# A change to a kernel

A Trainium2 kernel in Tile for eight cores. Each change is traced through the code before it is run; then its result is given, and at the end why.

## The inputs

From the reference program:

~~~python
kernel_name = 'mk_adaln_d1_jaxref_r8_2824ef'
~~~

The reference program's inputs, by name, type and shape, before any split over the cores:

~~~text
L0_attn_x: bfloat16 [1, 2048, 128]
L0_attn_Wq: bfloat16 [128, 128]
L0_attn_bq: bfloat16 [128]
L0_attn_Wk: bfloat16 [128, 128]
L0_attn_bk: bfloat16 [128]
L0_attn_Wv: bfloat16 [128, 128]
L0_attn_bv: bfloat16 [128]
L0_attn_Wo: bfloat16 [128, 128]
L0_attn_bo: bfloat16 [128]
L0_attn_Wpk: bfloat16 [128, 128]
L0_attn_bpk: bfloat16 [128]
L0_attn_Wpq: bfloat16 [128, 128]
L0_attn_bpq: bfloat16 [128]
L0_attn_rel_emb: bfloat16 [128, 128]
L0_ffn_q_nw: bfloat16 [255, 128]
L0_ffn_q_nb: bfloat16 [255]
L0_ffn_q_w1: bfloat16 [256, 128, 16]
L0_ffn_q_b1: bfloat16 [256, 16]
L0_ffn_q_w2: bfloat16 [256, 16, 128]
L0_ffn_q_b2: bfloat16 [256, 128]
L0_ffn_k_nw: bfloat16 [255, 128]
L0_ffn_k_nb: bfloat16 [255]
L0_ffn_k_w1: bfloat16 [256, 128, 16]
L0_ffn_k_b1: bfloat16 [256, 16]
L0_ffn_k_w2: bfloat16 [256, 16, 128]
L0_ffn_k_b2: bfloat16 [256, 128]
L0_ffn_v_nw: bfloat16 [255, 128]
L0_ffn_v_nb: bfloat16 [255]
L0_ffn_v_w1: bfloat16 [256, 128, 16]
L0_ffn_v_b1: bfloat16 [256, 16]
L0_ffn_v_w2: bfloat16 [256, 16, 128]
L0_ffn_v_b2: bfloat16 [256, 128]
L0_ffn_f_nw: bfloat16 [255, 128]
L0_ffn_f_nb: bfloat16 [255]
L0_ffn_f_w1: bfloat16 [256, 128, 16]
L0_ffn_f_b1: bfloat16 [256, 16]
L0_ffn_f_w2: bfloat16 [256, 16, 128]
L0_ffn_f_b2: bfloat16 [256, 128]
L0_c: bfloat16 [1, 128]
L0_wmod: bfloat16 [128, 768]
~~~

## The kernel

This version passes the check below. Parts that the changes do not touch are left out, as marked.

~~~python
import math
import ml_dtypes
import numpy as np
import concourse.bass as bass
from concourse import mybir
from concourse.kernels.custom_comms import mesh
BF = mybir.dt.bfloat16
F32 = mybir.dt.float32
AF = mybir.ActivationFunctionType
ALU = mybir.AluOpType
AX = mybir.AxisListType
GROUPS = [list(range(8))]
T, D, NH, DK, SPAN = 2048, 128, 16, 8, 64
SC1 = 1.0 / math.sqrt(DK * 3)
SC2 = 1.0 / math.sqrt(D)
BIG = float(2.0**100)
TREES = ("q", "k", "v", "f")
KROWS = 11
# ... lines 19 to 23 left out
def _consts():
# ... lines 25 to 29 left out
    for leaf in range(256):
        node, rights = 0, 0
        for lev in range(7, -1, -1):
            b = (leaf >> lev) & 1
            a[node, leaf] = 1.0 if b else -1.0
            rights += b
            node = 2 * node + 1 + b
# ... lines 37 to 45 stand in the diff
        for d in range(8):
            sel[(g // 2) * 8 + d, 0, 32 * g + d] = 1
    for h in range(2):
        for q in range(128):
            sel[h * 8 + q // 16, 1 + h, q] = 1
            for hf in range(2):
                sel[h * 8 + hf * 4 + q // 32, 3 + 2 * h + hf, q] = 1
# ... lines 53 to 60 left out
    c["mcol"] = np.stack([r == 8, r == 9, r == 10, (r == 8) | (r == 9), np.where(p < 64, 0.0, -1.0)], 1)
    return c
def kernel(tc, ins, outs):
    nc = tc.nc
    I = {k[3:]: v[:] for k, v in ins.items()}
# ... lines 66 to 72 stand in the diff
        width += cn[n].shape[1]
    cdram = nc.inline_tensor(np.concatenate([cn[n].astype(np.float32) for n in names], 1).astype(ml_dtypes.bfloat16), name="kconst")
    with (
        tc.sbuf_pool(name="keep", bufs=1) as K,
        tc.sbuf_pool(name="work", bufs=2) as W,
        tc.psum_pool(name="ps_s", bufs=2) as PS,
        tc.psum_pool(name="ps_pv", bufs=1) as PP,
        tc.psum_pool(name="ps_w", bufs=3) as PW,
    ):
        def pw(name="w", dt=F32, n=512):
# ... lines 83 to 147 stand in the diff
        nc.vector.reciprocal(out=sg[:, 2:3], in_=sg[:, 1:2])
        nc.vector.tensor_tensor(out=sg[:, 3:4], in0=sg[:, 2:3], in1=cc[:], op=ALU.mult)
        cs = K.tile([128, 2, 128], BF, name="cs")
        nc.vector.tensor_copy(out=cs[:, 0, :], in_=sg[:, 3:4].to_broadcast([128, 128]))
        nc.vector.tensor_tensor(out=cs[:, 1, :], in0=sg[:, 3:4].to_broadcast([128, 128]), in1=cs[:, 0, :], op=ALU.subtract)
        mcp = pw("mcp")
        for j in range(2):
            for i in range(2):
                nc.tensor.matmul(mcp[:, j : j + 1], lhsT=wm[:, 128 * j : 128 * j + 128], rhs=cs[:, i, 0:1], start=(i == 0 and j == 0), stop=(i == 1), skip_group_check=True)
# ... lines 157 to 182 stand in the diff
            sb = K.tile([128, rows], BF, name=name)
            nc.vector.tensor_copy(out=sb[:], in_=ps[:, 0:rows])
            return sb
# ... lines 186 to 199 stand in the diff
            nc.vector.memset(wF[n][:], 0.0)
            nc.vector.tensor_copy(
                out=wF[n][:].rearrange("p (h r e) -> p h r e", h=2, r=2)[:, :, :, 0:8],
                in_=w80t[:, 16 * i : 16 * i + 16].rearrange("p (h e) -> p h e", h=2).unsqueeze(2).to_broadcast([128, 2, 2, 8]),
            )
        wX = K.tile([128, 2, 8, 16], BF, name="wX")
        nc.vector.tensor_copy(out=wX[:].rearrange("p h d r -> p (h d) r"), in_=w80t[:, 0:16].unsqueeze(2).to_broadcast([128, 16, 16]))
# ... lines 207 to 211 left out
        bl = K.tile([128, 7, 4], F32, name="bl")
# ... lines 213 to 246 left out
        bQ = K.tile([128, 3], F32, name="bQ")
        nc.vector.tensor_tensor(out=bQ[:, 0:1], in0=bqF, in1=bpqF, op=ALU.add)
        nc.vector.tensor_scalar(out=bQ[:, 1:3], in0=PQs[:], scalar1=bqF, scalar2=m89, op0=ALU.add, op1=ALU.add)
        PR = K.tile([16, 2, 384], BF, name="PR")
        tps = pw("tps")
        nc.tensor.matmul(tps[0:16, 0:128], lhsT=w80t[:, 48:64], rhs=relt[:], start=True, stop=True, skip_group_check=True)
        nc.tensor.matmul(tps[0:16, 128:256], lhsT=w80t[:, 64:80], rhs=reltr[:], start=False, stop=True, skip_group_check=True)
        for j, (lo, o) in enumerate(((127, 0), (128, 128))):
            nc.vector.tensor_copy(out=PR[:, j, lo : lo + 128], in_=tps[0:16, o : o + 128])
# ... lines 256 to 285 stand in the diff
            for n in range(4):
                nc.tensor.transpose(ps[:, 128 * n : 128 * n + 128], xh[:, 4 * b + n, :], C["ident"])
            nc.scalar.activation(out=hT[:, 512 * b : 512 * b + 512], in_=ps[:, 0:512], func=AF.Identity, scale=mcol[:, 1:2], bias=mcol[:, 0:1])
        KFt = K.tile([128, 3, 2048], BF, name="KFt", tag="sh3")
        KF = [KFt[:, v, :] for v in range(3)]
        QF = [K.tile([128, 2, 512], BF, name=f"QF{v}") for v in range(3)]
        X1 = K.tile([128, 2, 2048], BF, name="X1", tag="sh4")
        Y = K.tile([128, 4, 2048], BF, name="Y", tag="sh5")
        V = K.tile([128, 16, 2, 9], BF, name="V")
        for ch in range(2):
            ps = pw("qp")
            for g in range(4):
                c0 = ch * 1024 + (g % 2) * 512
                nc.tensor.matmul(ps[32 * g : 32 * g + 32, :], lhsT=wF["q"][:, 32 * g : 32 * g + 32], rhs=hT[:, c0 : c0 + 512], start=True, stop=True, tile_position=(0, 32 * g))
            for v in (2, 1, 0):
                nc.scalar.activation(out=QF[v][:, ch, :], in_=ps[:], func=AF.Identity, bias=bQ[:, v : v + 1])
        for b in range(4):
            sl = slice(512 * b, 512 * b + 512)
            ps = pw("kp")
            nc.tensor.matmul(ps[:], lhsT=wF["k"][:], rhs=hT[:, sl], start=True, stop=True)
            nc.vector.tensor_scalar(out=KF[2][:, sl], in0=ps[:], scalar1=bK[:, 2:3], scalar2=None, op0=ALU.add)
            nc.scalar.activation(out=KF[1][:, sl], in_=ps[:], func=AF.Identity, bias=bK[:, 1:2])
            nc.vector.tensor_scalar(out=KF[0][:, sl], in0=ps[:], scalar1=bK[:, 0:1], scalar2=None, op0=ALU.add)
        vps = pw("vp")
        for n in range(16):
            nc.tensor.matmul(vps[:, 16 * n : 16 * n + 16], lhsT=hT[:, 128 * n : 128 * n + 128], rhs=w80t[:, 32:48], start=(n == 0), stop=True, skip_group_check=True)
        nc.vector.memset(V[:], 1.0)
        for h in range(2):
            nc.vector.tensor_tensor(
                out=V[:, :, h, 0:8],
                in0=vps[:, 0:256].rearrange("p (n e) -> p n e", e=16)[:, :, 8 * h : 8 * h + 8],
                in1=bvb[:, 8 * h : 8 * h + 8].unsqueeze(1).to_broadcast([128, 16, 8]),
                op=ALU.add,
            )
        for b in range(4):
            sl = slice(512 * b, 512 * b + 512)
# ... lines 322 to 332 stand in the diff
                g, lo = 2 * h + sub, qc + 512 * sub
                hi = lo + 512
                segs = [(2, lo, min(hi, k0 - 64)), (0, max(lo, k0 - 64), min(hi, k0 + 192)), (1, max(lo, k0 + 192), hi)]
                segs = [x for x in segs if x[1] < x[2]]
                a0, a1 = max(lo, k0 - 64), min(hi, k0 + 192)
                near = a0 < a1
                for i, (v, a, b) in enumerate(segs):
                    nc.tensor.matmul(
                        s[:, a - qc : b - qc],
                        lhsT=KF[v][32 * g : 32 * g + KROWS, k0 : k0 + 128],
                        rhs=QF[v][32 * g : 32 * g + KROWS, ch, a - lo : b - lo],
                        start=(i == 0), stop=not near, tile_position=(32 * g, 0), skip_group_check=True,
                    )
                if not near:
                    continue
                for q in range(a0, a1, 16):
                    o = 240 - (q - k0 + 64)
                    nc.tensor.matmul(s[:, q - qc : q - qc + 16], lhsT=SX[:, h, o : o + 128], rhs=X1[:, h, q : q + 16], start=False, stop=False, skip_group_check=True)
                for hf in range(2):
                    for a in range(4):
                        o = 96 - 32 * a + (a0 - k0 + 64)
                        nc.tensor.matmul(
                            s[32 * a : 32 * a + 32, a0 - qc : a1 - qc],
                            lhsT=Y[:, 2 * h + hf, k0 + 32 * a : k0 + 32 * a + 32],
# ... lines 357 to 372 stand in the diff
            nc.vector.tensor_tensor(
                out=cx[:].rearrange("p a (b c) -> p (a b) c", c=8), in0=pv[:, :, :, 0:8].rearrange("p a b c -> p (a b) c"),
# ... lines 375 to 394 stand in the diff
        nc.vector.memset(ones[:], 1.0)
        def routing(t, xT, n):
            lg = pw("lg")
            for hf in range(2):
                o = lg[:, hf * n : hf * n + n]
# ... lines 400 to 408 stand in the diff
                for q in range(q0, q0 + per):
                    for hf in range(2):
# ... lines 411 to 417 stand in the diff
            first = True
            for c0 in range(0, 32, per):
                hp = pw("hp")
                for c in range(c0, c0 + per):
                    o = hp[:, (c - c0) * n : (c - c0) * n + n]
                    nc.tensor.matmul(o, lhsT=W1[t][:, 8 * c : 8 * c + 8, :].rearrange("p a b -> p (a b)"), rhs=xT[:, 0, :], start=(c == c0), stop=False, skip_group_check=True)
                    nc.tensor.matmul(o, lhsT=TB[t][:, c // 8, 8 * (c % 8) : 8 * (c % 8) + 8, :].rearrange("p a b -> p (a b)"), rhs=M[:, c // 8, :], start=False, stop=True, skip_group_check=True)
                gt = W.tile([128, per, n], BF, name="gt", bufs=3, tag="gt")
                act(gt[:].rearrange("p a b -> p (a b)"), hp[:], c0 // per)
                for c in range(c0, c0 + per):
                    if tok_major:
                        for j in range(n // 128):
                            nc.tensor.matmul(acc[:, 128 * j : 128 * j + 128], lhsT=gt[:, c - c0, 128 * j : 128 * j + 128], rhs=W2[t][:, c, :], start=(first and j == 0), stop=False, skip_group_check=True)
# ... lines 431 to 443 stand in the diff
            if k % 2 == 0:
                nc.scalar.activation(out=o, in_=i, func=AF.Relu)
            else:
                relu_dve(o, i, k)
        def gelu(o, i, k):
# ... lines 449 to 453 left out
        def token_stage(ch, got, relu):
            cps = pw("cps", BF, 1024)
            nc.tensor.transpose(cps[:, 0:128], got[:].rearrange("p a b -> p (a b)"), C["ident"])
            cT = W.tile([128, 128], BF, name="cT")
            nc.vector.tensor_copy(out=cT[:], in_=cps[:, 0:128])
            op = pw("op")
            nc.tensor.matmul(op[:, 0:128], lhsT=cT[:], rhs=wot[:], start=True, stop=True)
# ... lines 461 to 466 stand in the diff
            nc.vector.bn_aggr(out=s2[:, 0:2], in_=s6[:])
            rstd_small(s2[:, 3:4], s2[:, 1:2], s2[:, 2:3])
            h2 = W.tile([128, 128], F32, name="h2")
            nc.vector.tensor_scalar(out=h2[:], in0=xx, scalar1=s2[:, 0:1], scalar2=s2[:, 3:4], op0=ALU.subtract, op1=ALU.mult)
            nc.vector.tensor_tensor(out=h2[:], in0=h2[:], in1=mb[:, 2, :], op=ALU.mult)
            nc.vector.tensor_tensor(out=h2[:], in0=h2[:], in1=mb[:, 1, :], op=ALU.add)
            u6 = W.tile([128, 6], F32, name="u6")
            u2 = W.tile([128, 5], F32, name="u2")
            nc.vector.bn_stats(out=u6[:], in_=h2[:])
            nc.vector.bn_aggr(out=u2[:, 0:2], in_=u6[:])
            nc.vector.tensor_scalar(out=u2[:, 1:2], in0=u2[:, 1:2], scalar1=128.0 / 127.0, scalar2=1e-18, op0=ALU.mult, op1=ALU.max)
            nc.scalar.activation(out=u2[:, 2:3], in_=u2[:, 1:2], func=AF.Ln)
# ... lines 479 to 498 stand in the diff
            sp = []
            for c in range(2):
                s = PS.tile([128, 1024], F32, tag="s", name="s2p")
                for j in range(2):
                    nc.tensor.matmul(s[:, 512 * j : 512 * j + 512], lhsT=qT[:, t, :], rhs=every[c][:, 4 * j : 4 * j + 4, 0:128], start=True, stop=True)
                nc.vector.tensor_reduce(out=mx[:, c : c + 1], in_=s[:], axis=AX.X, op=ALU.max)
                sp.append(s)
            nc.vector.tensor_tensor(out=mx[:, 2:3], in0=mx[:, 0:1], in1=mx[:, 1:2], op=ALU.max)
            nc.vector.tensor_scalar(out=mx[:, 3:4], in0=mx[:, 2:3], scalar1=-SC2, scalar2=None, op0=ALU.mult)
            ls = W.tile([128, 4], F32, name="ls")
            yp = pw("yp2")
            for c in range(2):
                p2 = W.tile([128, 1024], BF, name="p2", tag="p", bufs=3)
                nc.scalar.activation(out=p2[:], in_=sp[c][:], func=AF.Exp, scale=SC2, bias=mx[:, 3:4], accum_out=ls[:, c : c + 1])
# ... lines 513 to 519 stand in the diff
            nc.vector.tensor_tensor(out=ls[:, 2:3], in0=ls[:, 0:1], in1=ls[:, 1:2], op=ALU.add)
# ... lines 521 to 527 stand in the diff
        ob = K.tile([128, 256], BF, name="ob")
        nc.vector.tensor_tensor(out=ob[:], in0=ot[:].rearrange("p a b -> p (a b)"), in1=x1[:].rearrange("p a b -> p (a b)"), op=ALU.add)
        oe = K.tile([128, 8, 256], BF, name="oe", tag="sh2")
        mesh.tile_mesh_allgather_device(tc, oe[:], ob[:], "R p f -> S p R f", replica_groups=GROUPS)
        for c in range(2):
            nc.sync.dma_start(out=out[0][1024 * c : 1024 * c + 1024].rearrange("(r p) d -> p r d", p=128), in_=oe[:, :, 128 * c : 128 * c + 128])
~~~

## The check

Each version is built for the chip and then run in the instruction-level simulator with its race detector on. The run must end, and the outputs must be finite and agree with the reference within bounds. A version can fail by a data race, a semaphore race, a deadlock, NaN or inf, wrong values, a read of memory that it has not written, or a refusal by the build. The simulator fills memory that was never written with NaN and refuses most reads of bytes that still belong to an earlier tile. Tile gives a tile its slot at its first write; tiles of one tag take their slots in the order in which the code first writes them, while other ready work may be reordered; a deadlock over slots is found when the kernel is built.

## Change 1, to the kernel above

~~~diff
--- before.py
+++ after.py
@@ -37,9 +37,8 @@
         a[255, leaf] = -rights
     a = a.reshape(2, 128, 4, 64).transpose(1, 0, 2, 3)
     c["path"] = np.concatenate([a, a], axis=3).reshape(128, 1024)
-    t = np.arange(512)
-    c["mx"] = (t[None] % 16 == 15 - p[:, None] % 16)
-    c["my"] = (t[None] % 32 == 31 - p[:, None] % 32)
+    c["mx"] = np.arange(16)[None] == 15 - p[:, None] % 16
+    c["my"] = np.arange(32)[None] == 31 - p[:, None] % 32
     c["i64"] = np.arange(64)[None] == p[:, None] % 64
     sel = np.zeros((16, 7, 128))
     for g in range(4):
@@ -66,7 +65,7 @@
     out = outs[0][:]
     nc.scalar.preload_act_table_set("natural_log_exp_and_others")
     cn = _consts()
-    names = list(cn)
+    names = [n for n in cn if n != "path"] + ["path"]
     offs, width = {}, 0
     for n in names:
         offs[n] = (width, cn[n].shape[1])
@@ -83,65 +82,49 @@
             return PW.tile([128, n], dt, tag="w", name=name)
         xt = K.tile([128, 16, 128], BF, name="xt", tag="sh0")
         xv = I["attn_x"][0].rearrange("(n p) d -> p n d", p=128)
+        early = offs["path"][0]
+        ct = K.tile([128, early], BF, name="ct")
+        C = {n: ct[:, o : o + w] for n, (o, w) in offs.items() if n != "path"}
+        path = K.tile([128, 1024], BF, name="path")
+        C["path"] = path[:]
         w80 = K.tile([80, 128], BF, name="w80")
-        for i, n in enumerate(("Wq", "Wk", "Wv", "Wpk", "Wpq")):
-            nc.scalar.dma_start(out=w80[16 * i : 16 * i + 16, :], in_=I["attn_" + n][:, :])
-        for i in range(2):
-            nc.sync.dma_start(out=xt[:, 8 * i : 8 * i + 8, :], in_=xv[:, 8 * i : 8 * i + 8, :])
-        ct = K.tile([128, width], BF, name="ct")
-        nc.scalar.dma_start(out=ct[:], in_=cdram[:, :])
-        C = {n: ct[:, o : o + w] for n, (o, w) in offs.items()}
         rel = K.tile([128, 128], BF, name="rel")
+        cc = K.tile([128, 1], BF, name="cc")
+        wm = K.tile([128, 768], BF, name="wm")
+        bcol = K.tile([16, 4], BF, name="bcol")
+        nc.sync.dma_start(out=xt[:, 0:8, :], in_=xv[:, 0:8, :])
+        nc.scalar.dma_start(out=cc[:], in_=I["c"].rearrange("a d -> d a"))
+        nc.sync.dma_start(out=xt[:, 8:16, :], in_=xv[:, 8:16, :])
+        nc.scalar.dma_start(out=ct[:], in_=cdram[:, 0:early])
+        for i, n in enumerate(("Wq", "Wk", "Wpk", "Wpq", "Wv")):
+            o = 16 * ("Wq", "Wk", "Wv", "Wpk", "Wpq").index(n)
+            nc.gpsimd.dma_start(out=w80[o : o + 16, :], in_=I["attn_" + n][:, :])
+        nc.scalar.dma_start(out=wm[:], in_=I["wmod"][:, :])
         nc.scalar.dma_start(out=rel[:], in_=I["attn_rel_emb"][:, :])
-        bcol = K.tile([16, 4], BF, name="bcol")
         for i, n in enumerate(("bq", "bk", "bpq")):
-            nc.scalar.dma_start(out=bcol[:, i : i + 1], in_=I["attn_" + n].unsqueeze(1))
+            nc.gpsimd.dma_start(out=bcol[:, i : i + 1], in_=I["attn_" + n].unsqueeze(1))
         bvb = K.tile([128, 16], BF, name="bvb")
         nc.scalar.dma_start(out=bvb[:], in_=I["attn_bv"].partition_broadcast(128))
-        bob = K.tile([128, 128], BF, name="bob")
-        nc.scalar.dma_start(out=bob[:], in_=I["attn_bo"].partition_broadcast(128))
-        cc = K.tile([128, 1], BF, name="cc")
-        nc.sync.dma_start(out=cc[:], in_=I["c"].rearrange("a d -> d a"))
-        wm = K.tile([128, 768], BF, name="wm")
-        nc.sync.dma_start(out=wm[:], in_=I["wmod"][:, :])
-        wo = K.tile([128, 128], BF, name="wo")
-        nc.sync.dma_start(out=wo[:], in_=I["attn_Wo"][:, :])
-        pid = nc.sync.partition_id()
-        xo = K.tile([128, 2, 128], BF, name="xo")
-        for ch in range(2):
-            nc.sync.dma_start(out=xo[:, ch, :], in_=I["attn_x"][0][bass.ds(pid * 128 + ch * 1024, 128), :])
-        nw, b1v, b2q, nbr, W1, W2 = {}, {}, {}, {}, {}, {}
-        for t in TREES:
-            nw[t] = K.tile([128, 2, 128], BF, name="nw" + t)
-            nc.vector.memset(nw[t][96:128, 1, :], 0.0)
-            nc.sync.dma_start(out=nw[t][:, 0, :], in_=I[f"ffn_{t}_nw"][0:128, :])
-            nc.sync.dma_start(out=nw[t][0:127, 1, :], in_=I[f"ffn_{t}_nw"][128:255, :])
-            nbr[t] = K.tile([1, 256], BF, name="nb" + t)
-            nc.vector.memset(nbr[t][:], 1.0)
-            nc.sync.dma_start(out=nbr[t][:, 0:255], in_=I[f"ffn_{t}_nb"].unsqueeze(0))
-            b1v[t] = K.tile([128, 4, 16], BF, name="b1" + t)
-            nc.vector.memset(b1v[t][64:128, :, :], BIG)
-            nc.sync.dma_start(out=b1v[t][0:64, :, :], in_=I[f"ffn_{t}_b1"].rearrange("(q r) l -> r q l", r=64))
-            b2q[t] = K.tile([128, 4, 128], BF, name="b2" + t)
-            nc.vector.memset(b2q[t][64:128, :, :], 0.0)
-            nc.sync.dma_start(out=b2q[t][0:64, :, :], in_=I[f"ffn_{t}_b2"].rearrange("(q r) d -> r q d", r=64))
-        def load_tree(t, tags=(None, None, None)):
-            W1[t] = K.tile([128, 256, 16], BF, name="W1" + t, tag=tags[0] or "W1" + t)
-            W2[t] = K.tile([128, 32, 128], BF, name="W2" + t, tag=tags[1] or "W2" + t)
-            for i in range(4):
-                nc.sync.dma_start(out=W1[t][:, 64 * i : 64 * i + 64, :], in_=I[f"ffn_{t}_w1"][64 * i : 64 * i + 64].rearrange("e d l -> d e l"))
-            nc.sync.dma_start(out=W2[t][:], in_=I[f"ffn_{t}_w2"].rearrange("e l d -> (e l) d").rearrange("(c p) d -> p c d", p=128))
-            TB[t] = K.tile([128, 4, 64, 16], BF, name="TB" + t, tag=tags[2] or "TB" + t)
-            for q in range(4):
-                nc.gpsimd.tensor_tensor(
-                    out=TB[t][:, q],
-                    in0=C["i64"].unsqueeze(2).to_broadcast([128, 64, 16]),
-                    in1=b1v[t][:, q, :].unsqueeze(1).to_broadcast([128, 64, 16]),
-                    op=ALU.mult,
-                )
-        TB = {}
-        for t in ("k", "v", "q"):
-            load_tree(t)
+        eps = K.tile([128, 1], F32, name="eps")
+        nc.vector.memset(eps[:], 1e-5)
+        st = K.tile([128, 16, 6], F32, name="st")
+        for n in range(16):
+            nc.vector.bn_stats(out=st[:, n, :], in_=xt[:, n, :])
+        ag = K.tile([128, 6, 16], F32, name="ag")
+        me, mo = st[:, :, 1], st[:, :, 4]
+        nc.vector.tensor_tensor(out=ag[:, 0, :], in0=me, in1=mo, op=ALU.add)
+        nc.vector.tensor_tensor(out=ag[:, 1, :], in0=me, in1=mo, op=ALU.subtract)
+        nc.vector.tensor_tensor(out=ag[:, 2, :], in0=st[:, :, 2], in1=st[:, :, 5], op=ALU.add)
+        nc.vector.tensor_tensor(out=ag[:, 1, :], in0=ag[:, 1, :], in1=ag[:, 1, :], op=ALU.mult)
+        nc.vector.tensor_scalar(out=ag[:, 2, :], in0=ag[:, 2, :], scalar1=1.0 / 128, scalar2=None, op0=ALU.mult)
+        nc.vector.scalar_tensor_tensor(out=ag[:, 3, :], in0=ag[:, 1, :], scalar=0.25, in1=ag[:, 2, :], op0=ALU.mult, op1=ALU.add)
+        nc.scalar.activation(out=ag[:, 4, :], in_=ag[:, 3, :], func=AF.Ln, bias=eps[:])
+        nc.scalar.activation(out=ag[:, 5, :], in_=ag[:, 4, :], func=AF.Exp, scale=-0.5)
+        nc.vector.tensor_scalar(out=ag[:, 0, :], in0=ag[:, 0, :], scalar1=0.5, scalar2=None, op0=ALU.mult)
+        xh = K.tile([128, 16, 128], BF, name="xh", tag="sh2")
+        for n in range(16):
+            eng = nc.gpsimd if n % 4 == 3 else nc.vector
+            eng.tensor_scalar(out=xh[:, n, :], in0=xt[:, n, :], scalar1=ag[:, 0, n : n + 1], scalar2=ag[:, 5, n : n + 1], op0=ALU.subtract, op1=ALU.mult)
         sg = K.tile([128, 4], F32, name="sg")
         nc.scalar.activation(out=sg[:, 0:1], in_=cc[:], func=AF.Exp, scale=-1.0)
         nc.vector.tensor_scalar(out=sg[:, 1:2], in0=sg[:, 0:1], scalar1=1.0, scalar2=None, op0=ALU.add)
@@ -157,26 +140,6 @@
         mcol = K.tile([128, 2], F32, name="mcol")
         nc.vector.tensor_copy(out=mcol[:, 0:1], in_=mcp[:, 0:1])
         nc.vector.tensor_scalar(out=mcol[:, 1:2], in0=mcp[:, 1:2], scalar1=1.0, scalar2=None, op0=ALU.add)
-        mb = K.tile([128, 4, 128], F32, name="mb")
-        mbp = pw("mbp")
-        for i in range(2):
-            nc.tensor.matmul(mbp[:], lhsT=cs[:, i, :], rhs=wm[:, 256:768], start=(i == 0), stop=(i == 1))
-        nc.vector.tensor_copy(out=mb[:].rearrange("p a b -> p (a b)"), in_=mbp[:])
-        nc.vector.tensor_scalar(out=mb[:, 2, :], in0=mb[:, 2, :], scalar1=1.0, scalar2=None, op0=ALU.add)
-        for j in (0, 3):
-            sgn = W.tile([128, 128], F32, name="sgn")
-            mag = W.tile([128, 128], F32, name="mag")
-            nc.vector.tensor_scalar(out=sgn[:], in0=mb[:, j, :], scalar1=0.0, scalar2=2.0, op0=ALU.is_ge, op1=ALU.mult)
-            nc.vector.scalar_tensor_tensor(out=mag[:], in0=mb[:, j, :], scalar=-1.0, in1=mb[:, j, :], op0=ALU.mult, op1=ALU.max)
-            nc.vector.tensor_scalar(out=mag[:], in0=mag[:], scalar1=0.25, scalar2=None, op0=ALU.max)
-            nc.vector.scalar_tensor_tensor(out=mb[:, j, :], in0=sgn[:], scalar=-1.0, in1=mag[:], op0=ALU.add, op1=ALU.mult)
-        xg = K.tile([128, 2, 128], F32, name="xg")
-        gbo = K.tile([128, 128], F32, name="gbo")
-        nc.vector.tensor_tensor(out=gbo[:], in0=mb[:, 0, :], in1=bob[:], op=ALU.mult)
-        for ch in range(2):
-            nc.vector.tensor_tensor(out=xg[:, ch, :], in0=gbo[:], in1=xo[:, ch, :], op=ALU.add)
-        eps = K.tile([128, 1], F32, name="eps")
-        nc.vector.memset(eps[:], 1e-5)
         def transposed(in_, rows, name, ident=None):
             ps = pw(name + "p", BF, 1024)
             nc.tensor.transpose(ps[:, 0:rows], in_, (C["ident"] if ident is None else ident)[0:rows, 0:rows])
@@ -186,14 +149,6 @@
         w80t = transposed(w80[:], 80, "w80t")
         relt = transposed(rel[:], 128, "relt")
         reltr = transposed(rel[:], 128, "reltr", C["anti"])
-        wot = transposed(wo[:], 128, "wot")
-        nwt = {}
-        for t in TREES:
-            ps = pw("nwp", BF, 1024)
-            for i in range(2):
-                nc.tensor.transpose(ps[:, 128 * i : 128 * i + 128], nw[t][:, i, :], C["ident"])
-            nwt[t] = K.tile([128, 256], BF, name="nwt" + t)
-            nc.vector.tensor_copy(out=nwt[t][:], in_=ps[:, 0:256])
         wF = {}
         for i, n in ((0, "q"), (1, "k"), (3, "pk"), (4, "pq")):
             wF[n] = K.tile([128, 128], BF, name="wF" + n)
@@ -256,30 +211,54 @@
             nc.vector.tensor_copy(out=PR[:, j, 0:lo], in_=tps[0:16, o : o + 1].to_broadcast([16, lo]))
             nc.vector.tensor_copy(out=PR[:, j, lo + 128 : 384], in_=tps[0:16, o + 127 : o + 128].to_broadcast([16, 256 - lo]))
         prd = nc.dram_tensor("prd", [16, 2, 384], BF)
-        nc.scalar.dma_start(out=prd[:, :, :], in_=PR[:])
+        nc.sync.dma_start(out=prd[:, :, :], in_=PR[:])
         SX = K.tile([128, 2, 368], BF, name="SX")
         RY = K.tile([128, 4, 352], BF, name="RY")
         for h in range(2):
-            nc.scalar.dma_start(out=SX[:, h, :], in_=bass.AP(prd, h * 8 * 768, [[768, 8], [1, 16], [1, 368]]))
+            nc.sync.dma_start(out=SX[:, h, :], in_=bass.AP(prd, h * 8 * 768, [[768, 8], [1, 16], [1, 368]]))
             for hf in range(2):
-                nc.scalar.dma_start(out=RY[:, 2 * h + hf, :], in_=bass.AP(prd, (h * 8 + hf * 4) * 768 + 384, [[768, 4], [1, 32], [1, 352]]))
-        st = K.tile([128, 16, 6], F32, name="st")
-        for n in range(16):
-            nc.vector.bn_stats(out=st[:, n, :], in_=xt[:, n, :])
-        ag = K.tile([128, 6, 16], F32, name="ag")
-        me, mo = st[:, :, 1], st[:, :, 4]
-        nc.vector.tensor_tensor(out=ag[:, 0, :], in0=me, in1=mo, op=ALU.add)
-        nc.vector.tensor_tensor(out=ag[:, 1, :], in0=me, in1=mo, op=ALU.subtract)
-        nc.vector.tensor_tensor(out=ag[:, 2, :], in0=st[:, :, 2], in1=st[:, :, 5], op=ALU.add)
-        nc.vector.tensor_tensor(out=ag[:, 1, :], in0=ag[:, 1, :], in1=ag[:, 1, :], op=ALU.mult)
-        nc.vector.tensor_scalar(out=ag[:, 2, :], in0=ag[:, 2, :], scalar1=1.0 / 128, scalar2=None, op0=ALU.mult)
-        nc.vector.scalar_tensor_tensor(out=ag[:, 3, :], in0=ag[:, 1, :], scalar=0.25, in1=ag[:, 2, :], op0=ALU.mult, op1=ALU.add)
-        nc.scalar.activation(out=ag[:, 4, :], in_=ag[:, 3, :], func=AF.Ln, bias=eps[:])
-        nc.scalar.activation(out=ag[:, 5, :], in_=ag[:, 4, :], func=AF.Exp, scale=-0.5)
-        nc.vector.tensor_scalar(out=ag[:, 0, :], in0=ag[:, 0, :], scalar1=0.5, scalar2=None, op0=ALU.mult)
-        xh = K.tile([128, 16, 128], BF, name="xh", tag="sh2")
-        for n in range(16):
-            nc.vector.tensor_scalar(out=xh[:, n, :], in0=xt[:, n, :], scalar1=ag[:, 0, n : n + 1], scalar2=ag[:, 5, n : n + 1], op0=ALU.subtract, op1=ALU.mult)
+                nc.sync.dma_start(out=RY[:, 2 * h + hf, :], in_=bass.AP(prd, (h * 8 + hf * 4) * 768 + 384, [[768, 4], [1, 32], [1, 352]]))
+        nc.sync.dma_start(out=path[:], in_=cdram[:, early:width])
+        bob = K.tile([128, 128], BF, name="bob")
+        nc.sync.dma_start(out=bob[:], in_=I["attn_bo"].partition_broadcast(128))
+        wo = K.tile([128, 128], BF, name="wo")
+        nc.sync.dma_start(out=wo[:], in_=I["attn_Wo"][:, :])
+        pid = nc.sync.partition_id()
+        xo = K.tile([128, 2, 128], BF, name="xo")
+        for ch in range(2):
+            nc.sync.dma_start(out=xo[:, ch, :], in_=I["attn_x"][0][bass.ds(pid * 128 + ch * 1024, 128), :])
+        nw, b1v, b2q, nbr, W1, W2 = {}, {}, {}, {}, {}, {}
+        for t in TREES:
+            nw[t] = K.tile([128, 2, 128], BF, name="nw" + t)
+            nc.gpsimd.memset(nw[t][96:128, 1, :], 0.0)
+            nc.sync.dma_start(out=nw[t][:, 0, :], in_=I[f"ffn_{t}_nw"][0:128, :])
+            nc.sync.dma_start(out=nw[t][0:127, 1, :], in_=I[f"ffn_{t}_nw"][128:255, :])
+            nbr[t] = K.tile([1, 256], BF, name="nb" + t)
+            nc.gpsimd.memset(nbr[t][:], 1.0)
+            nc.sync.dma_start(out=nbr[t][:, 0:255], in_=I[f"ffn_{t}_nb"].unsqueeze(0))
+            b1v[t] = K.tile([128, 4, 16], BF, name="b1" + t)
+            nc.gpsimd.memset(b1v[t][64:128, :, :], BIG)
+            nc.sync.dma_start(out=b1v[t][0:64, :, :], in_=I[f"ffn_{t}_b1"].rearrange("(q r) l -> r q l", r=64))
+            b2q[t] = K.tile([128, 4, 128], BF, name="b2" + t)
+            nc.gpsimd.memset(b2q[t][64:128, :, :], 0.0)
+            nc.sync.dma_start(out=b2q[t][0:64, :, :], in_=I[f"ffn_{t}_b2"].rearrange("(q r) d -> r q d", r=64))
+        def load_tree(t, tags=(None, None, None)):
+            W1[t] = K.tile([128, 256, 16], BF, name="W1" + t, tag=tags[0] or "W1" + t)
+            W2[t] = K.tile([128, 32, 128], BF, name="W2" + t, tag=tags[1] or "W2" + t)
+            for i in range(4):
+                nc.sync.dma_start(out=W1[t][:, 64 * i : 64 * i + 64, :], in_=I[f"ffn_{t}_w1"][64 * i : 64 * i + 64].rearrange("e d l -> d e l"))
+            nc.sync.dma_start(out=W2[t][:], in_=I[f"ffn_{t}_w2"].rearrange("e l d -> (e l) d").rearrange("(c p) d -> p c d", p=128))
+            TB[t] = K.tile([128, 4, 64, 16], BF, name="TB" + t, tag=tags[2] or "TB" + t)
+            for q in range(4):
+                nc.gpsimd.tensor_tensor(
+                    out=TB[t][:, q],
+                    in0=C["i64"].unsqueeze(2).to_broadcast([128, 64, 16]),
+                    in1=b1v[t][:, q, :].unsqueeze(1).to_broadcast([128, 64, 16]),
+                    op=ALU.mult,
+                )
+        TB = {}
+        for t in ("k", "v", "q"):
+            load_tree(t)
         hT = K.tile([128, 2048], BF, name="hT", tag="sh1")
         for b in range(4):
             ps = pw("hTp", BF, 1024)
@@ -322,11 +301,37 @@
             for h in range(2):
                 ps = pw("xp")
                 nc.tensor.matmul(ps[:], lhsT=wX[:, h].rearrange("p d r -> p (d r)"), rhs=hT[:, sl], start=True, stop=True)
-                nc.vector.scalar_tensor_tensor(out=X1[:, h, sl], in0=ps[:], scalar=bl[:, 1 + h, 0:1], in1=C["mx"], op0=ALU.add, op1=ALU.mult)
+                nc.vector.scalar_tensor_tensor(out=X1[:, h, sl].rearrange("p (a b) -> p a b", b=16), in0=ps[:].rearrange("p (a b) -> p a b", b=16), scalar=bl[:, 1 + h, 0:1], in1=C["mx"].unsqueeze(1).to_broadcast([128, 32, 16]), op0=ALU.add, op1=ALU.mult)
             for j in range(4):
                 ps = pw("yp")
                 nc.tensor.matmul(ps[:], lhsT=wY[:, j].rearrange("p d r -> p (d r)"), rhs=hT[:, sl], start=True, stop=True)
-                nc.vector.scalar_tensor_tensor(out=Y[:, j, sl], in0=ps[:], scalar=bl[:, 3 + j, 1:2], in1=C["my"], op0=ALU.add, op1=ALU.mult)
+                nc.vector.scalar_tensor_tensor(out=Y[:, j, sl].rearrange("p (a b) -> p a b", b=32), in0=ps[:].rearrange("p (a b) -> p a b", b=32), scalar=bl[:, 3 + j, 1:2], in1=C["my"].unsqueeze(1).to_broadcast([128, 16, 32]), op0=ALU.add, op1=ALU.mult)
+        nwt = {}
+        for t in TREES:
+            ps = pw("nwp", BF, 1024)
+            for i in range(2):
+                nc.tensor.transpose(ps[:, 128 * i : 128 * i + 128], nw[t][:, i, :], C["ident"])
+            nwt[t] = K.tile([128, 256], BF, name="nwt" + t)
+            nc.vector.tensor_copy(out=nwt[t][:], in_=ps[:, 0:256])
+        mb = K.tile([128, 4, 128], F32, name="mb")
+        mbp = pw("mbp")
+        for i in range(2):
+            nc.tensor.matmul(mbp[:], lhsT=cs[:, i, :], rhs=wm[:, 256:768], start=(i == 0), stop=(i == 1))
+        nc.vector.tensor_copy(out=mb[:].rearrange("p a b -> p (a b)"), in_=mbp[:])
+        nc.vector.tensor_scalar(out=mb[:, 2, :], in0=mb[:, 2, :], scalar1=1.0, scalar2=None, op0=ALU.add)
+        for j in (0, 3):
+            sgn = W.tile([128, 128], F32, name="sgn", bufs=1)
+            mag = W.tile([128, 128], F32, name="mag", bufs=1)
+            nc.vector.tensor_scalar(out=sgn[:], in0=mb[:, j, :], scalar1=0.0, scalar2=2.0, op0=ALU.is_ge, op1=ALU.mult)
+            nc.vector.scalar_tensor_tensor(out=mag[:], in0=mb[:, j, :], scalar=-1.0, in1=mb[:, j, :], op0=ALU.mult, op1=ALU.max)
+            nc.vector.tensor_scalar(out=mag[:], in0=mag[:], scalar1=0.25, scalar2=None, op0=ALU.max)
+            nc.vector.scalar_tensor_tensor(out=mb[:, j, :], in0=sgn[:], scalar=-1.0, in1=mag[:], op0=ALU.add, op1=ALU.mult)
+        xg = K.tile([128, 2, 128], F32, name="xg")
+        gbo = K.tile([128, 128], F32, name="gbo")
+        nc.vector.tensor_tensor(out=gbo[:], in0=mb[:, 0, :], in1=bob[:], op=ALU.mult)
+        for ch in range(2):
+            nc.vector.tensor_tensor(out=xg[:, ch, :], in0=gbo[:], in1=xo[:, ch, :], op=ALU.add)
+        wot = transposed(wo[:], 128, "wot")
         def attention_scores(ch, kb, h, s):
             k0, qc = kb * 128, ch * 1024
             for sub in range(2):
@@ -357,16 +362,128 @@
                             rhs=RY[:, 2 * h + hf, o : o + a1 - a0],
                             start=False, stop=(hf == 1), tile_position=(0, 32 * a), skip_group_check=True,
                         )
-        def attention_chunk(ch, order):
+        def near_scores(ch, kg, h, s):
+            qc = ch * 1024
+            for half in range(2):
+                bank = s[:, 512 * half : 512 * half + 512].rearrange("p (k j) -> p k j", j=128)
+                first = True
+                for i in range(4):
+                    k0 = (kg + i) * 128
+                    w0 = k0 - 64 + 128 * half
+                    for sub in range(2):
+                        g, lo = 2 * h + sub, qc + 512 * sub
+                        a, b = max(lo, w0), min(lo + 512, w0 + 128)
+                        if a >= b:
+                            continue
+                        nc.tensor.matmul(
+                            bank[:, i, a - w0 : b - w0],
+                            lhsT=KF[0][32 * g : 32 * g + KROWS, k0 : k0 + 128],
+                            rhs=QF[0][32 * g : 32 * g + KROWS, ch, a - lo : b - lo],
+                            start=first, stop=False, tile_position=(32 * g, 0), skip_group_check=True,
+                        )
+                        first = False
+                for j in range(0, 128, 16):
+                    ks = [i for i in range(4) if qc <= (kg + i) * 128 - 64 + 128 * half + j < qc + 1024]
+                    i0, n = ks[0], len(ks)
+                    q = (kg + i0) * 128 - 64 + 128 * half + j
+                    o = 240 - 128 * half - j
+                    x = X1[:, h, q : q + 16]
+                    x = bass.AP(x.tensor, x.offset, [x.ap[0], [128, n], [1, 16]])
+                    nc.tensor.matmul(bank[:, i0 : i0 + n, j : j + 16], lhsT=SX[:, h, o : o + 128], rhs=x, start=False, stop=False, skip_group_check=True)
+                for i in range(4):
+                    k0 = (kg + i) * 128
+                    w0 = k0 - 64 + 128 * half
+                    a, b = max(qc, w0), min(qc + 1024, w0 + 128)
+                    for hf in range(2):
+                        for c in range(4):
+                            o = 96 - 32 * c + (a - k0 + 64)
+                            nc.tensor.matmul(
+                                bank[32 * c : 32 * c + 32, i, a - w0 : b - w0],
+                                lhsT=Y[:, 2 * h + hf, k0 + 32 * c : k0 + 32 * c + 32],
+                                rhs=RY[:, 2 * h + hf, o : o + b - a],
+                                start=False, stop=(hf == 1), tile_position=(0, 32 * c), skip_group_check=True,
+                            )
+        def near_exp(ch, kg, s, p):
+            qc = ch * 1024
+            for half in range(2):
+                bank = s[:, 512 * half : 512 * half + 512].rearrange("p (k j) -> p k j", j=128)
+                runs = []
+                for i in range(4):
+                    w0 = (kg + i) * 128 - 64 + 128 * half
+                    a, b = max(qc, w0), min(qc + 1024, w0 + 128)
+                    if runs and runs[-1][2:] == [a - w0, b - w0]:
+                        runs[-1][1] += 1
+                    else:
+                        runs.append([i, 1, a - w0, b - w0])
+                for i, n, a, b in runs:
+                    o = p[:, i, (kg + i) * 128 - 64 + 128 * half + a - qc :]
+                    o = bass.AP(o.tensor, o.offset, [o.ap[0], [1152, n], [1, b - a]])
+                    nc.scalar.activation(out=o, in_=bank[:, i : i + n, a:b], func=AF.Exp, scale=SC1)
+        def far_scores(ch, kb, h, s):
+            k0, qc = kb * 128, ch * 1024
+            segs = []
+            for sub in range(2):
+                g, lo = 2 * h + sub, qc + 512 * sub
+                hi = lo + 512
+                first = True
+                for v, a, b in ((2, lo, min(hi, k0 - 64)), (1, max(lo, k0 + 192), hi)):
+                    if a >= b:
+                        continue
+                    nc.tensor.matmul(
+                        s[:, a - qc : b - qc],
+                        lhsT=KF[v][32 * g : 32 * g + KROWS, k0 : k0 + 128],
+                        rhs=QF[v][32 * g : 32 * g + KROWS, ch, a - lo : b - lo],
+                        start=first, stop=True, tile_position=(32 * g, 0), skip_group_check=True,
+                    )
+                    first = False
+                    if segs and segs[-1][1] == a - qc:
+                        segs[-1][1] = b - qc
+                    else:
+                        segs.append([a - qc, b - qc])
+            return segs
+        def attention_chunk(ch, singles, groups, res):
             pv = PP.tile([128, 8, 2, 9], F32, tag="pv", name="pv")
-            for i, kb in enumerate(order):
+            seq = [(kb, h, None) for kb in singles for h in range(2)]
+            for kg in groups:
                 for h in range(2):
-                    s = PS.tile([128, 1024], F32, tag="s", name="s")
+                    seq.append((kg, h, "near"))
+                    seq += [(kg + i, h, "far") for i in range(4)]
+            st_, pg = {}, {}
+            def scores(i):
+                if i >= len(seq):
+                    return
+                kb, h, kind = seq[i]
+                s = PS.tile([128, 1024], F32, tag="s", name="s")
+                segs = [[0, 1024]]
+                if kind == "near":
+                    near_scores(ch, kb, h, s)
+                elif kind == "far":
+                    segs = far_scores(ch, kb, h, s)
+                else:
                     attention_scores(ch, kb, h, s)
-                    p = W.tile([128, 1024], BF, name="p", tag="p", bufs=3)
-                    nc.scalar.activation(out=p[:], in_=s[:], func=AF.Exp, scale=SC1)
-                    for qt in range(8):
-                        nc.tensor.matmul(pv[:, qt, h, :], lhsT=p[:, 128 * qt : 128 * qt + 128], rhs=V[:, kb, h, :], start=(i == 0 and h == 0 and qt == 0), stop=(i == 15), skip_group_check=True)
+                st_[i] = s, segs
+            scores(0)
+            scores(1)
+            started = False
+            for i, (kb, h, kind) in enumerate(seq):
+                s, segs = st_.pop(i)
+                if kind == "near":
+                    pgt = W.tile([128, 4, 1024], BF, name="pg", tag="pg", bufs=2)
+                    near_exp(ch, kb, s, pgt)
+                    scores(i + 2)
+                    yield
+                    continue
+                if kind == "far":
+                    p = pgt[:, kb % 4, :]
+                else:
+                    p = W.tile([128, 1024], BF, name="p", tag="p", bufs=3)[:]
+                for a, b in segs:
+                    nc.scalar.activation(out=p[:, a:b], in_=s[:, a:b], func=AF.Exp, scale=SC1)
+                scores(i + 2)
+                for qt in range(8):
+                    nc.tensor.matmul(pv[:, qt, h, :], lhsT=p[:, 128 * qt : 128 * qt + 128], rhs=V[:, kb, h, :], start=not started, stop=(i >= len(seq) - 6), skip_group_check=True)
+                    started = True
+                yield
             rc = W.tile([128, 8, 2], F32, name="rc")
             nc.vector.reciprocal(out=rc[:], in_=pv[:, :, :, 8])
             cx = W.tile([128, 8, 16], BF, name="cx")
@@ -375,20 +492,20 @@
                 in1=rc[:].rearrange("p a b -> p (a b)").unsqueeze(2).to_broadcast([128, 16, 8]), op=ALU.mult)
             got = W.tile([128, 8, 16], BF, name="got")
             mesh.tile_mesh_alltoall_device(tc, got[:], cx[:], replica_groups=GROUPS)
-            return got
+            res.append(got)
         def rstd_small(out_, in_, tmp):
             nc.scalar.activation(out=tmp, in_=in_, func=AF.Ln, bias=eps[:])
             nc.scalar.activation(out=out_, in_=tmp, func=AF.Exp, scale=-0.5)
         def split_transpose(src, nt, name):
-            hi = W.tile([128, nt, 128], BF, name=name + "h")
-            lo = W.tile([128, nt, 128], BF, name=name + "l")
+            hi = W.tile([128, nt, 128], BF, name=name + "h", bufs=1)
+            lo = W.tile([128, nt, 128], BF, name=name + "l", bufs=1)
             nc.vector.tensor_copy(out=hi[:], in_=src)
             nc.vector.tensor_tensor(out=lo[:], in0=src, in1=hi[:], op=ALU.subtract)
             ps = pw(name + "p", BF, 1024)
             for j, a in enumerate((hi, lo)):
                 for t in range(nt):
                     nc.tensor.transpose(ps[:, (j * nt + t) * 128 : (j * nt + t) * 128 + 128], a[:, t, :], C["ident"])
-            xT = W.tile([128, 2, nt * 128], BF, name=name + "T")
+            xT = W.tile([128, 2, nt * 128], BF, name=name + "T", bufs=2 // nt)
             nc.vector.tensor_copy(out=xT[:].rearrange("p a b -> p (a b)"), in_=ps[:, 0 : 2 * nt * 128])
             return xT
         ones = K.tile([1, 256], BF, name="ones")
@@ -400,9 +517,9 @@
                 nc.tensor.matmul(o, lhsT=nbr[t][:, 128 * hf : 128 * hf + 128], rhs=ones[:, 0:n], start=(hf == 0), stop=False, skip_group_check=True)
                 for j in range(2):
                     nc.tensor.matmul(o, lhsT=nwt[t][:, 128 * hf : 128 * hf + 128], rhs=xT[:, j, :], start=False, stop=(j == 1), skip_group_check=True)
-            dd = W.tile([128, 2, n], BF, name=f"dd{n}")
+            dd = W.tile([128, 2, n], BF, name=f"dd{n}", bufs=256 // n)
             nc.vector.tensor_scalar(out=dd[:].rearrange("p a b -> p (a b)"), in0=lg[:, 0 : 2 * n], scalar1=0.0, scalar2=None, op0=ALU.is_gt)
-            M = W.tile([128, 4, n], BF, name=f"M{n}")
+            M = W.tile([128, 4, n], BF, name=f"M{n}", bufs=256 // n)
             per = 512 // n
             for q0 in range(0, 4, per):
                 sc = pw("sc")
@@ -411,7 +528,7 @@
                         nc.tensor.matmul(sc[:, (q - q0) * n : (q - q0) * n + n], lhsT=C["path"][:, 512 * hf + 128 * q : 512 * hf + 128 * q + 128], rhs=dd[:, hf, :], start=(q == q0 and hf == 0), stop=(hf == 1), skip_group_check=True)
                 nc.vector.tensor_scalar(out=M[:, q0 : q0 + per, :].rearrange("p a b -> p (a b)"), in0=sc[:], scalar1=0.0, scalar2=mshift, op0=ALU.is_equal, op1=ALU.add)
             return M
-        def tree(t, xT, n, act, tok_major):
+        def tree(t, xT, n, act, tok_major, res):
             M = routing(t, xT, n)
             acc = pw("acc")
             per = 512 // n
@@ -431,13 +548,14 @@
                     else:
                         nc.tensor.matmul(acc[:, 0:n], lhsT=W2[t][:, c, :], rhs=gt[:, c - c0, :], start=first, stop=False, skip_group_check=True)
                     first = False
+                yield
             for q in range(4):
                 if tok_major:
                     for j in range(n // 128):
                         nc.tensor.matmul(acc[:, 128 * j : 128 * j + 128], lhsT=M[:, q, 128 * j : 128 * j + 128], rhs=b2q[t][:, q, :], start=False, stop=(q == 3), skip_group_check=True)
                 else:
                     nc.tensor.matmul(acc[:, 0:n], lhsT=b2q[t][:, q, :], rhs=M[:, q, :], start=False, stop=(q == 3), skip_group_check=True)
-            return acc
+            res.append(acc)
         def relu_dve(o, i, k):
             nc.vector.tensor_scalar(out=o, in0=i, scalar1=0.0, scalar2=None, op0=ALU.max)
         def relu_both(o, i, k):
@@ -461,6 +579,7 @@
             xx = x1[:, ch, :]
             nc.vector.tensor_tensor(out=xx, in0=op[:, 0:128], in1=mb[:, 0, :], op=ALU.mult)
             nc.vector.tensor_tensor(out=xx, in0=xx, in1=xg[:, ch, :], op=ALU.add)
+            yield
             s6 = W.tile([128, 6], F32, name="s6")
             s2 = W.tile([128, 4], F32, name="s2")
             nc.vector.bn_stats(out=s6[:], in_=xx)
@@ -479,20 +598,33 @@
             nc.scalar.activation(out=u2[:, 3:4], in_=u2[:, 2:3], func=AF.Exp, scale=0.5)
             rstd_small(u2[:, 4:5], u2[:, 3:4], u2[:, 2:3])
             nc.vector.tensor_scalar(out=xn[:, ch, :], in0=h2[:], scalar1=u2[:, 0:1], scalar2=u2[:, 4:5], op0=ALU.subtract, op1=ALU.mult)
+            yield
             xT = split_transpose(xn[:, ch : ch + 1, :], 1, "xs")
             kv = W.tile([128, 256], BF, name="kv")
-            a = tree("k", xT, 128, relu, False)
+            yield from tree("k", xT, 128, relu, False, r := [])
+            a = r[0]
             nc.vector.tensor_copy(out=kv[:, 0:128], in_=a[:, 0:128])
-            a = tree("v", xT, 128, relu, True)
+            yield from tree("v", xT, 128, relu, True, r := [])
+            a = r[0]
             nc.vector.tensor_copy(out=kv[:, 128:256], in_=a[:, 0:128])
             mesh.tile_mesh_allgather_device(tc, every[ch][:], kv[:], "R p f -> S p R f", replica_groups=GROUPS)
-            a = tree("q", xT, 128, relu, False)
+            yield from tree("q", xT, 128, relu, False, r := [])
+            a = r[0]
             nc.vector.tensor_copy(out=qT[:, ch, :], in_=a[:, 0:128])
-        gotA = attention_chunk(0, [9, 10, 11, 12, 13, 14, 15, 8] + list(range(8)))
-        gotB = attention_chunk(1, list(range(16)))
+        def run(g):
+            for _ in g:
+                pass
+        gA, gB = [], []
+        run(attention_chunk(0, [9, 10, 11, 12, 13, 14, 15, 8], [0, 4], gA))
+        stage = None
+        for i, _ in enumerate(attention_chunk(1, list(range(8)), [8, 12], gB)):
+            if i == 3:
+                stage = token_stage(0, gA[0], relu_dve)
+            if stage is not None:
+                next(stage, None)
+        run(stage)
         load_tree("f", ("sh4", "sh3", "sh5"))
-        token_stage(0, gotA, relu_dve)
-        token_stage(1, gotB, relu_both)
+        run(token_stage(1, gB[0], relu_both))
         y = K.tile([128, 2, 128], F32, name="y")
         for t in range(2):
             mx = W.tile([128, 4], F32, name="mx")
@@ -513,7 +645,7 @@
                 ptp = pw("ptp", BF, 1024)
                 for r in range(8):
                     nc.tensor.transpose(ptp[:, 128 * r : 128 * r + 128], p2[:, 128 * r : 128 * r + 128], C["ident"])
-                pt = W.tile([128, 1024], BF, name="pt")
+                pt = W.tile([128, 1024], BF, name="pt", tag="p", bufs=3)
                 nc.vector.tensor_copy(out=pt[:], in_=ptp[:])
                 for r in range(8):
                     nc.tensor.matmul(yp[:, 0:128], lhsT=pt[:, 128 * r : 128 * r + 128], rhs=every[c][:, r, 128:256], start=(c == 0 and r == 0), stop=(c == 1 and r == 7))
@@ -521,7 +653,8 @@
             nc.vector.reciprocal(out=ls[:, 3:4], in_=ls[:, 2:3])
             nc.vector.scalar_tensor_tensor(out=y[:, t, :], in0=yp[:, 0:128], scalar=ls[:, 3:4], in1=xn[:, t, :], op0=ALU.mult, op1=ALU.add)
         yT = split_transpose(y[:], 2, "ys")
-        a = tree("f", yT, 256, gelu, True)
+        run(tree("f", yT, 256, gelu, True, r := []))
+        a = r[0]
         ot = K.tile([128, 2, 128], F32, name="ot")
         nc.vector.tensor_tensor(out=ot[:].rearrange("p a b -> p (a b)"), in0=a[:, 0:256], in1=y[:].rearrange("p a b -> p (a b)"), op=ALU.add)
         nc.vector.tensor_tensor(out=ot[:], in0=ot[:], in1=mb[:, 3, :].unsqueeze(1).to_broadcast([128, 2, 128]), op=ALU.mult)
~~~

### Trace

1. Hunks in order.
 - `mx`/`my` shrink to 16 and 32 columns.
 - `names` puts `path` last. It gets its own tile and its own DMA of `cdram[:, early:width]`.
 - The load block is reordered over the sync, scalar and gpsimd queues. The statistics and `xh` move up, and every fourth `xh` slice runs on gpsimd.
 - `mb`, `xg`, `wot`, `nwt` and the tree loads move down. Memsets go to gpsimd.
 - `prd`, SX and RY DMAs go to sync.
 - X1 and Y take a broadcast mask.
 - New: `near_scores`, `near_exp`, `far_scores`. `attention_chunk` becomes a generator with scores two ahead and a tag `pg` (bufs=2).
 - Several `bufs` drop, and `pt` joins tag `p`.
 - `tree` and `token_stage` become generators, with stage 0 interleaved into chunk 1.

2. Does each constant still land under its name? `early = offs["path"][0]` is the sum of all other widths, because `path` is last. `ct` holds exactly those columns, and `path` is filled from `early:width`, 1024 columns. Its reader, `lhsT=C["path"][...]` in `routing`, comes later in the code.

3. Mask values: the old `t % 16 == 15 - p % 16` is periodic in t. The new view `"p (a b) -> p a b", b=16` with `to_broadcast([128, 32, 16])` repeats the same 16 columns. For Y it is 16 blocks of 32. Both come to 512. The operands are one PSUM tensor, one SBUF tensor and one pointer scalar on VectorE, which is legal.

4. Moved reads: `cs` and `wm` sit in bufs=1 pool K under their own tags, so the later `mbp` matmuls still find them. `eps` is set before its first use in `ag[:, 4, :]`. The gpsimd `xh` slices read only SBUF, as do its memsets; PSUM is not touched. `xo`, `bob` and `wo` are loaded before `xg` and `wot`.

5. Score slots: tag `s` has two slots. `scores(0)` and `scores(1)` fill them; at trip i the exp reads s_i, then `scores(i + 2)` reuses that slot. At i=0 this is s2 over s0, at i=17 s19 over s17, and at i=34 `i >= len(seq)` returns, since the sequence has 16+20=36 entries. No cycle forms. `pg` has two slots: near h0 takes one, near h1 the other, and the next group's h0 waits for four far products already issued earlier.

6. Is every column of `pgt` written before the V product? Take kb=0, ch=0. Half 0 has w0=-64, a=0, b=64, so the run is `[0, 1, 64, 128]` and it writes 0..63. Half 1 writes 64..191. `far_scores` writes 192..1023. For kb=3, near covers 320..575 and far covers 0..319 and 576..1023. For kb=7 near is 832..1023, clipped, and far is 0..831. The strided output step of 1152 is one row of 1024 plus 128 columns. The row `kb % 4` equals the near index, since groups begin at 0, 4, 8 and 12. All columns are covered.

7. Near arithmetic: in `o = 240 - 128 * half - j`, q-k0+64 equals 128·half+j, as in the old formula. It spans 240 down to 0, and 240+128=368 fits SX. For RY the largest end is 96+128+128=352, its width. The batched X1 AP steps 128 per i. For kg=0, half 0, j=0, `ks` is [1,2,3] and q starts at 64.

8. Accumulation flags in near: `first` gives one start per half bank, with M=128, so all four quadrants are cleared. Later matmuls onto fresh columns overwrite, and SX and Y then add. In far, each sub starts its own bank once. `pv` starts once, and its h columns are disjoint. The values look right if the matmuls execute one at a time.

9. Do matmuls from different row tiles share a bank? The old `attention_scores` sends sub 0 to columns 0..511 and sub 1 to 512..1023, two banks, each with one KF row tile. In `near_scores` the bank is chosen by `half`, while `tile_position=(32 * g, 0)` follows `g = 2 * h + sub`. Take ch=0, kg=0, half=1, h=0. For i=0..2 the windows 64..191, 192..319 and 320..447 lie in sub 0, so row tile 0. For i=3, w0=448: sub 0 gives 448..511 on row tile 0, then sub 1 gives 512..575 on row tile 32. Both write `bank[:, 3, ...]`, at columns 0:64 and 64:128, in all four quadrants of one bank.

10. Does anything separate those two? They are consecutive TensorE instructions, and Tile gives a TensorE pair queue order only. The operands use KROWS=11 rows at different 32-row groups, so the array can run them together. The Trainium skill's PSUM page states that different row tiles may not access one bank at the same time and that software must synchronise them; for row tiles of one tiling mode in one bank and quadrant this raises a collision at four or more fp32 columns per matmul. Here there are 64. In-order start and end do not close it, since the tensor engine page has such tiles overlapping. The same happens at kg=4, half=0, i=0: w0=448, sub 0 then sub 1. In chunk 1, kg=8 and kg=12 repeat both.

11. Do the following SX matmuls raise the same doubt? They use K=128 rows from row 0, which is a different tiling mode from the 32-row KF products, and the collision is between row tiles of one tiling mode. The Y matmuls, with their column tiles, also use K=128 rows from row 0, so the same holds for them. The finding stays limited to the sub 0 to sub 1 step.

12. Interleaving: stage 0 runs from i=3 to i=35, 33 calls. It yields 1+1+8+8+8=26 times, so it finishes, and `run(stage)` finds it exhausted. Only that stage uses tag `w` there: acc and rolling hp tiles against three slots. `gA[0]` exists after the first `run`. PSUM totals 4+1+3=8 banks.

13. Space: `pg` adds 16 KiB. The cuts (`pt` 4 KiB, M and dd 3 KiB, masks about 1.9 KiB, split tiles about 2.5 KiB, sgn and mag 1 KiB) return most of it. Tiles in omitted lines prevent forming a total. The mesh helpers' buffers are unseen as well, though every core keeps one order: exchange A, gather, exchange B, gather, and the last gather of `ob`.

14. Weighing: slots, indices, coverage and flags close by the lines above. What remains is step 10, which occurs on every run that reaches the first near group of chunk 0: two row tiles writing one bank with nothing between them. The forecast is a PSUM bank conflict, with the doubt being whether the simulator reports a conflict inside the one TensorE queue.

Verdict before the run: it fails with a data race (chance of passing: 45 in 100).

### Result

The version failed with a data race.

~~~text
concourse.bass_interp.WorkerRaceCondition: Worker process crashed during simulation: 1 (exit code 1), 2 (exit code 1), 3 (exit code 1), 4 (exit code 1), 5 (exit code 1), 6 (exit code 1), 7 (exit code 1), 8 (exit code 1)
Worker 1 raised bass_rust.PsumBankConflict: PSUM bank conflict (core 0): PE WRITE(s_816) and the earlier PE WRITE(s_816) both use PSUM bank 1, partitions 0-31, and nothing orders them: the earlier instruction is PE instruction #609 and engine PE is only synchronized with PE instructions through #501. PSUM collision: two Tensor Engine matmuls from different row tiles (stationary operands at SBUF partitions 0 and 32, tiling mode 32x128) write the same PSUM bank quadrant (partitions 0-127 and 0-127) without ordering. The PE array runs different row tiles of one tiling mode concurrently; on trn2 t [cut]
Prior Instruction I-864 :  PE Matmult out=[dt.float32@s_816_set+896:[[1024, 128], [1, 64]]] in=[dt.bfloat16@QF0_411_set+448:[[1024, 11], [1, 64]], dt.bfloat16@KFt_410_set+384:[[6144, 11], [1, 128]]] start_tensor_calc=False stop_tensor_calc=False tile_size=(32, 128) tile_position=(0, 0) ldweights=False  layer=timed_kernel
Current Instruction I-865 :  PE Matmult out=[dt.float32@s_816_set+960:[[1024, 128], [1, 64]]] in=[dt.bfloat16@QF0_411_set+32768:[[1024, 11], [1, 64]], dt.bfloat16@KFt_410_set+196992:[[6144, 11], [1, 128]]] start_tensor_calc=False stop_tensor_calc=False tile_size=(32, 128) tile_position=(32, 0) ldweights=False  layer=timed_kernel
Prior Instruction Traceback:
File "kernel.py", line 618, in kernel
run(attention_chunk(0, [9, 10, 11, 12, 13, 14, 15, 8], [0, 4], gA))
File "kernel.py", line 615, in run
for _ in g:
File "kernel.py", line 482, in attention_chunk
scores(i + 2)
File "kernel.py", line
~~~

## Trying a fix

Steps 9 and 10 found it: bank 1 is half 1 of `s_816`, and I-864 and I-865 are the i=3 pieces at columns 896 and 960, on row tiles 0 and 32. Mending only that pair leaves kg=4: its first bank also mixes i=0's row tile with that of i=1..3.

~~~diff
--- before.py
+++ after.py
@@ -279,4 +279,10 @@
             for v in (2, 1, 0):
                 nc.scalar.activation(out=QF[v][:, ch, :], in_=ps[:], func=AF.Identity, bias=bQ[:, v : v + 1])
+        QE = K.tile([128, 2, 128], BF, name="QE", tag="qe")
+        ps = pw("qe")
+        for ch in range(2):
+            c0 = ch * 1024 + 448
+            nc.tensor.matmul(ps[:, 128 * ch : 128 * ch + 128], lhsT=wF["q"][:], rhs=hT[:, c0 : c0 + 128], start=(ch == 0), stop=True, skip_group_check=True)
+        nc.scalar.activation(out=QE[:].rearrange("p a b -> p (a b)"), in_=ps[:, 0:256], func=AF.Identity, bias=bQ[:, 0:1])
         for b in range(4):
             sl = slice(512 * b, 512 * b + 512)
@@ -367,20 +373,20 @@
             for half in range(2):
                 bank = s[:, 512 * half : 512 * half + 512].rearrange("p (k j) -> p k j", j=128)
-                first = True
+                sub = (kg // 4) % 2
+                g, lo = 2 * h + sub, qc + 512 * sub
                 for i in range(4):
                     k0 = (kg + i) * 128
                     w0 = k0 - 64 + 128 * half
-                    for sub in range(2):
-                        g, lo = 2 * h + sub, qc + 512 * sub
-                        a, b = max(lo, w0), min(lo + 512, w0 + 128)
-                        if a >= b:
-                            continue
-                        nc.tensor.matmul(
-                            bank[:, i, a - w0 : b - w0],
-                            lhsT=KF[0][32 * g : 32 * g + KROWS, k0 : k0 + 128],
-                            rhs=QF[0][32 * g : 32 * g + KROWS, ch, a - lo : b - lo],
-                            start=first, stop=False, tile_position=(32 * g, 0), skip_group_check=True,
-                        )
-                        first = False
+                    a, b = max(qc, w0), min(qc + 1024, w0 + 128)
+                    if w0 == qc + 448:
+                        qr = QE[32 * g : 32 * g + KROWS, ch, :]
+                    else:
+                        qr = QF[0][32 * g : 32 * g + KROWS, ch, a - lo : b - lo]
+                    nc.tensor.matmul(
+                        bank[:, i, a - w0 : b - w0],
+                        lhsT=KF[0][32 * g : 32 * g + KROWS, k0 : k0 + 128],
+                        rhs=qr,
+                        start=(i == 0), stop=False, tile_position=(32 * g, 0), skip_group_check=True,
+                    )
                 for j in range(0, 128, 16):
                     ks = [i for i in range(4) if qc <= (kg + i) * 128 - 64 + 128 * half + j < qc + 1024]
@@ -659,5 +665,5 @@
         nc.vector.tensor_tensor(out=ot[:].rearrange("p a b -> p (a b)"), in0=a[:, 0:256], in1=y[:].rearrange("p a b -> p (a b)"), op=ALU.add)
         nc.vector.tensor_tensor(out=ot[:], in0=ot[:], in1=mb[:, 3, :].unsqueeze(1).to_broadcast([128, 2, 128]), op=ALU.mult)
-        ob = K.tile([128, 256], BF, name="ob")
+        ob = K.tile([128, 256], BF, name="ob", tag="qe")
         nc.vector.tensor_tensor(out=ob[:], in0=ot[:].rearrange("p a b -> p (a b)"), in1=x1[:].rearrange("p a b -> p (a b)"), op=ALU.add)
         oe = K.tile([128, 8, 256], BF, name="oe", tag="sh2")
~~~

Each near bank now uses one row tile: every window but the straddling one lies in one sub, and that one reads `QE`, which holds queries 448..575 in all four row groups. `QE` shares its 512 bytes with `ob`, written long after the last near product, so space does not grow. The row groups' biases are likely alike, being built in left-out lines. Faults later in the interleaved stage or the exchanges may have been hidden; none is visible. Chance of passing: 70 in 100.

The patched version passed the check.

The run confirms that the conflict is gone and that no second fault shows; the patched version was not run on a chip. The patch is a cure: inside a near bank the 32-row score products share one row tile, so they need no added ordering. It keeps the change's grouping. Building `QE` adds two matmuls and one activation, while each of the eight crossing windows now takes one score matmul in place of two. The guess that the row groups' biases agree rests on left-out lines.

## Why change 1 failed

The deciding rule is in the message and on the Trainium skill's PSUM page: different row tiles of one tiling mode run concurrently and may not write one bank and quadrant unordered. Tile gives such a pair queue order only. Before the change, `attention_scores` kept sub 0 in columns 0..511 and sub 1 in 512..1023, one row group's score products per bank.

A chip would be harmed too: that page reports error 1004 at four or more fp32 columns per matmul, and here there are 64.

The trace in hindsight. Steps 9 and 10 decided it, and both hold. Recounted: 36 entries, 26 yields, 8 PSUM banks, and cuts of about 12.4 KiB against 16 KiB for `pg`.

The doubt in step 14, whether a conflict inside the one TensorE queue is reported, is settled: it is. The other crossing windows, at kg=0 with h=1 and at kg=4, 8 and 12, were not reached in the failing run, which stopped at the first. The patched version passed through them. Step 13 left the space total open because of left-out lines, and the mesh helpers' buffers as unseen; the patched version passed with both as they stand. The trace named no second fault, and none appeared.

To carry over. When row-tiled matmuls are regrouped into new PSUM windows, list for each bank the row groups that write it, especially where a window crosses an operand's boundary. Two different row tiles of one tiling mode that write one bank and quadrant need an ordering that the TensorE queue does not give.
